# A change to a kernel

A Trainium2 kernel in raw Bass. Each change is traced through the code before it is run; then its result is given, and at the end why.

## The inputs

From the reference program:

~~~python
kernel_name = 'mk_cond_resid_d1_seqx_r2_c37050'
_drawn_inputs = setup_inputs
def setup_inputs(seed: int=0):
    np.random.seed(seed)
    _w = jnp.asarray
    def _rec_inputs():
        import jax
        import jax.numpy as jnp
        _rk = jax.random.key(seed)
        x = 7.22e-05 + 1 * jax.random.normal(jax.random.fold_in(_rk, 1), (8, 512, 1024), jnp.float32)
        _lenS = 512 - jax.random.randint(jax.random.fold_in(_rk, 7), (8,), 0, max(1, 512 // 4) + 1, jnp.int32)
        _lenS2 = 512 - jax.random.randint(jax.random.fold_in(_rk, 8), (8,), 0, max(1, 512 // 4) + 1, jnp.int32)
        cond_2048 = jax.random.bernoulli(jax.random.fold_in(_rk, 11), 0.5063, (8, 1024)).astype(jnp.float32)
        return (x, cond_2048)
    x, cond_2048 = _rec_inputs()
    def _L0_cond_setup():
        import jax, jax.numpy as jnp
        import numpy as np
        NH = 8
        NEG = -1e+30
        key = jax.random.key(seed)
        k1, k2, k3, k4 = jax.random.split(key, 4)
        B, D, T = (4, 512, 1024)
        x = jax.random.normal(k1, (B, D, T), dtype=jnp.float32)
        mask = jax.random.randint(k2, (B, T), 0, 2).astype(jnp.float32)
        lim = float(np.sqrt(6.0 / (D + D)))
        Wq = jax.random.uniform(k3, (D, D), dtype=jnp.float32, minval=-lim, maxval=lim)
        Wo = jax.random.uniform(k4, (D, D), dtype=jnp.float32, minval=-lim, maxval=lim)
        return {'x': x, 'mask': mask, 'Wq': Wq, 'Wo': Wo}
    _L0_cond_all = _L0_cond_setup()
    _L0_cond_in = {k: v for k, v in _L0_cond_all.items() if k in ('Wq', 'Wo')}
    del _L0_cond_all
    return {'x': x, 'cond_2048': cond_2048, 'L0_cond_Wq': _L0_cond_in['Wq'], 'L0_cond_Wo': _L0_cond_in['Wo']}
def setup_inputs(seed=0):
    import zlib
    import numpy as np
    out = dict(_drawn_inputs(seed))
    spreads = {}
    factors = {}
    for name, (base, spread) in spreads.items():
        noise = np.random.default_rng([zlib.crc32(name.encode()), seed]).standard_normal(out[name].shape)
        drawn = base * np.exp(spread * noise) if base else spread * noise
        out[name] = jnp.asarray(drawn.astype(out[name].dtype))
    for name, factor in factors.items():
        out[name] = (out[name] * factor).astype(out[name].dtype)
    return out
~~~

## The kernel

This version passes the check below. Parts that the changes do not touch are left out, as marked.

~~~python
from contextlib import ExitStack
import concourse.bass as bass
from concourse import mybir
F32 = mybir.dt.float32
F32R = mybir.dt.float32r
F16 = mybir.dt.float16
I32 = mybir.dt.int32
ALU = mybir.AluOpType
ACT = mybir.ActivationFunctionType
AX = mybir.AxisListType
P = 128
NB, D, T, NH, DK = 8, 512, 1024, 8, 64
NT = T // P
NC = D // P
NP = NH // 2
# ... lines 16 to 19 left out
SEMS = ["wq", "wo", "mask", "iota", "consts", "counts", "prefix", "ready", "chain",
        "ones", "wq_hi", "wo_hi", "w_lo", "idx",
        "xsum", "xbar_mm", "mh", "ml", "qb_mm", "qb", "qh", "ql", "const", "constd", "xadd",
        "xt_mm", "xh", "xl", "q_mm", "km", "off", "pad", "tq", "th", "z", "tl", "tv_mm", "v",
        "mx_mm", "mx", "mxp", "tb_mm", "nm", "s_mm", "exp", "acc", "pv", "den_mm",
        "den", "num", "rd", "ctx", "sel", "ctx_hi", "ctx_lo", "y_mm", "y", "xm0", "xm1"]
# ... lines 26 to 28 left out
class Eng:
# ... lines 30 to 32 left out
    def wait_ge(self, sem, value):
        if value > self.met.get(sem.name, 0):
            self.e.wait_ge(sem, value)
            self.met[sem.name] = value
class Plan:
    def __init__(self, nc, sb, stack, tag, width, narrow):
        W = self.W = width
        KT = self.KT = -(-W // P)
        KW = self.KW = KT * P
        self.narrow = narrow
        self.rows = [min(P, W - kt * P) for kt in range(KT)]
        self.keys = self.rows[:-1] + [65] if narrow else self.rows
# ... lines 45 to 47 left out
        self.U = 2 * KT
        self.nM = 4 if narrow else 2
        self.nP = 5 if narrow else 4
        self.nV = 3 if narrow else 1
        self.nQ = 2 if narrow else 4
# ... lines 53 to 59 stand in the diff
        self.P4 = [t(f"Plast{i}", [P, W], F32) for i in range(2 if narrow else 0)]
        self.rd = t("rd", [P, W], F32)
        self.cf = t("cf", [P, W], F32)
        self.acc = [t(f"acc{i}", [P, W], F32) for i in range(self.nS)]
        self.xh = t("xh", [P, NC, WX], F32R)
        self.xl = t("xl", [P, NC, WX], F32R)
        if narrow:
            self.ch = t("ctx_h", [P, NP, KW], F32R)
            self.cl = t("ctx_l", [P, NP, KW], F32R)
            self.mh, self.ml = self.xh[:, :, W:WX], self.xl[:, :, W:WX]
        else:
            self.ch, self.cl = self.xh, self.xl
            self.mh = t("xbar_h", [P, NC, 4], F32R)[:, :, :]
            self.ml = t("xbar_l", [P, NC, 4], F32R)[:, :, :]
        self.qb = t("qbar", [P, 2, NP, 4], F32)
        self.V = [t(f"V{i}", [P, KT, P], F32) for i in range(self.nV)]
        self.xs = [t(f"xs{i}", [P, D], F32) for i in range(self.nX)]
        self.xm = [t(f"xm{i}", [P, D], F32) for i in range(2)]
        self.xsum = t("xsum", [P, D], F32)
        self.const = t("const", [P, D], F32) if narrow else None
        self.km = t("km", [P, WX], F32)
# ... lines 81 to 87 left out
        self.mx = t("mx", [P, 2, 2 * NT], F32)
        self.off = t("off", [1, W], F32)
    def slot(self, b, kt):
        if not self.narrow:
            return kt
        return (b % 2) * 5 + kt if kt < 5 else 5 + kt
# ... lines 94 to 97 left out
    def p(self, g, kt, e):
        if self.narrow:
            return self.P4[e] if kt == self.KT - 1 else self.Pb[(8 * g + 2 * kt + e) % self.nP]
        return self.Pb[self.unit(g, kt, e) % self.nP]
    def p_before(self, g, kt, e):
        if self.narrow and kt == self.KT - 1:
            return g - 1, kt, e
        n = 8 if self.narrow else self.U
        g0, k = divmod(n * g + 2 * kt + e - self.nP, n)
        return g0, k // 2, k % 2
    def added(self, g, kt, e):
        return 2 * (self.KT - 1) * g + 2 * (kt - 1) + e + 1
# ... lines 110 to 113 left out
    def plane(self, i, n, lo, hi, rows):
        return self.M[i][rows, n * self.W + lo:n * self.W + hi]
# ... lines 116 to 123 left out
def attention_kernel(nc: bass.Bass, xt: bass.AP, maskp: bass.AP, wqt: bass.AP, wot: bass.AP,
                     wqn: bass.AP, out: bass.AP, narrow: int = NARROW):
    with ExitStack() as ctx:
        def sb(name, shape, dt, stack=ctx):
            return stack.enter_context(nc.sbuf_tensor(name, shape, dt))
        S = {n: ctx.enter_context(nc.semaphore("s_" + n)) for n in SEMS}
        G0 = ctx.enter_context(nc.psum_tensor("G0", [P, 1024], F32))
        G1 = ctx.enter_context(nc.psum_tensor("G1", [P, 1024], F32))
# ... lines 132 to 167 left out
        with ExitStack() as st:
            pn = Plan(nc, sb, st, "n", narrow, True)
        with ExitStack() as st:
            pw = Plan(nc, sb, st, "w", T, False)
# ... lines 172 to 190 left out
        def pe_prepare(e):
# ... lines 192 to 194 left out
            e.matmul(G1[:, 0:64], ones16[:, :], m16[:, :], start=True, stop=True).then_inc(S["prefix"])
        def dve_prepare(e):
# ... lines 197 to 209 left out
            tot = G1[:, 0:64].rearrange("p (b t) -> p b t", b=NB)
# ... lines 211 to 242 left out
        class Pe:
            def __init__(self, e, c):
                self.e, self.w, self.c = e, Eng(e), c
                self.bank = [None, None]
# ... lines 247 to 262 stand in the diff
                self.take(1)
                for k in range(NC):
                    ins = e.matmul(G1[:, 512 + 4 * k:516 + 4 * k], c.xsum[:, k * P:(k + 1) * P], ones[:, 0:4],
                                   start=True, stop=True)
                ins.then_inc(S["xbar_mm"])
                self.bank[1] = (S["ml"], b + 1)
            def q(self, g, f):
                e, w, c = self.e, self.w, self.c
                b, p = divmod(g, NP)
                w.wait_ge(S["xl"], c.KT * (b + 1))
                w.wait_ge(S["ml"], b + 1)
                w.wait_ge(S["w_lo"], 1)
                self.take(f)
                n = 0
                for k in range(NC):
                    for xx, ww in ((c.xh, wq_h), (c.xl, wq_h), (c.xh, wq_l)):
                        ins = e.matmul(G1[:, 512 * f:512 * f + c.HQ], ww[:, k, p * P:(p + 1) * P],
                                       xx[:, k, f * c.HQ:(f + 1) * c.HQ], start=n == 0, stop=n == 11)
                        n += 1
                self.bank[f] = (S["tq"], g + 1)
                if f:
                    ins.then_inc(S["q_mm"])
            def qbar(self, b):
                e, w, c = self.e, self.w, self.c
                w.wait_ge(S["ml"], b + 1)
                w.wait_ge(S["w_lo"], 1)
                self.take(0)
                for p in range(NP):
                    n = 0
                    for k in range(NC):
                        for xx, ww in ((c.mh, wq_h), (c.ml, wq_h), (c.mh, wq_l)):
                            ins = e.matmul(G1[:, 4 * p:4 * p + 4], ww[:, k, p * P:(p + 1) * P], xx[:, k, :],
# ... lines 295 to 297 left out
                self.bank[0] = (S["qb"], b + 1)
            def tv(self, g):
                e, w, c = self.e, self.w, self.c
                w.wait_ge(S["tq"], g + 1)
                self.take(0)
                self.take(1)
                for kt in range(c.KT):
                    ins = e.transpose(G1[0:c.keys[kt], kt * P:(kt + 1) * P],
                                      c.Tq[g % c.nQ][:, kt * P:kt * P + c.keys[kt]], ident[:, :])
                ins.then_inc(S["tv_mm"])
                self.bank = [(S["v"], g + 1)] * 2
            def mx(self, g, kt, h):
                e, w, c = self.e, self.w, self.c
                z, R = c.Z[h], c.rows[kt]
                u = c.unit(g, kt, h)
                w.wait_ge(S["ones"], 1)
                w.wait_ge(S["z"], 2 * g + h + 1)
                w.wait_ge(S["mx"], u)
                w.wait_ge(S["nm"], g)
                for f in range(2):
                    ins = e.matmul(G0[0:R, 512 * f:512 * f + c.HW], z[:, kt * P:kt * P + R],
                                   z[:, f * c.HW:(f + 1) * c.HW], start=True, stop=True)
                ins.then_inc(S["mx_mm"])
            def tb(self, g):
                e, w, c = self.e, self.w, self.c
                w.wait_ge(S["mxp"] if c.narrow else S["mx"], g + 1 if c.narrow else c.U * (g + 1))
                e.transpose(G0[0:c.U, 0:P], c.mx[:, g % 2, 0:c.U], ident[:, :]).then_inc(S["tb_mm"])
            def s(self, g, kt, h):
                e, w, c = self.e, self.w, self.c
                i, R, t = c.buf(g, h), c.rows[kt], c.unit(g, kt, h)
# ... lines 328 to 331 left out
                k0, k1 = kt * P, kt * P + R
                for f in range(2):
                    q0, q1 = f * c.HW, (f + 1) * c.HW
                    e.matmul(E[0:R, 512 * f:512 * f + c.HW], c.plane(i, 1, k0, k1, slice(0, DK + 2)),
                             c.plane(i, 2, q0, q1, slice(0, DK + 2)), start=True, stop=False)
                    ins = e.matmul(E[0:R, 512 * f:512 * f + c.HW], c.A[i][:, k0:k1],
                                   c.plane(i, 0, q0, q1, slice(0, P)), start=False, stop=True)
                ins.then_inc(S["s_mm"])
            def pv(self, g, kt):
                e, w, c = self.e, self.w, self.c
                R = c.keys[kt]
                w.wait_ge(S["exp"], c.unit(g, kt, 1) + 1)
                w.wait_ge(S["v"], g + 1)
                if R == 65:
                    w.wait_ge(S["pad"], 2 * (g // NP + 1))
                if kt == 0 and g:
                    w.wait_ge(S["num"], g)
                for f in range(2):
                    for h in range(2):
                        ins = e.matmul(O[DK * h:DK * (h + 1), 512 * f:512 * f + c.HW],
                                       c.V[g % c.nV][0:R, kt, DK * h:DK * (h + 1)],
                                       c.p(g, kt, h)[0:R, f * c.HW:(f + 1) * c.HW],
                                       start=kt == 0, stop=kt == c.KT - 1)
                ins.then_inc(S["pv"])
            def den(self, g):
                e, w, c = self.e, self.w, self.c
                w.wait_ge(S["acc"], c.added(g, c.KT - 1, 1))
                self.take(0)
                self.take(1)
                for f in range(2):
                    for h in range(2):
                        ins = e.matmul(G1[DK * h:DK * (h + 1), 512 * f:512 * f + c.HW], ones[:, 0:DK],
                                       c.acc[(2 * g + h) % c.nS][:, f * c.HW:(f + 1) * c.HW], start=True, stop=True)
                ins.then_inc(S["den_mm"])
# ... lines 366 to 372 stand in the diff
                    w.wait_ge(S["ql"], b + 1)
                self.take(i)
                m = 0
                for p in range(NP):
                    for cc, ww in ((c.ch, wo_h), (c.cl, wo_h), (c.ch, wo_l)):
                        ins = e.matmul(G1[:, 512 * i:512 * i + D], cc[:, p, kt * P:(kt + 1) * P], ww[:, p, :],
                                       start=m == 0, stop=m == 11)
                        m += 1
                ins.then_inc(S["y_mm"])
                self.bank[i] = (S["y"], c.KT * b + n + 1)
        class Act:
            def __init__(self, e, c):
                self.e, self.w, self.c = e, Eng(e), c
            def weights(self):
                e, w = self.e, self.w
                w.wait_ge(S["wq"], 16)
# ... lines 389 to 398 stand in the diff
                        w.wait_ge(S["y_mm"], c.KT * b)
                part = G1[:, 512 * i:512 * i + D].rearrange("p (c n) -> p c n", c=NC)[:, :, 0:R]
                e.activation(c.xh[:, :, kt * P:kt * P + R], part, ACT.Copy).then_inc(S["xh"])
            def mean(self, b):
                e, w, c = self.e, self.w, self.c
                w.wait_ge(S["xbar_mm"], b + 1)
                if b:
                    w.wait_ge(S["q_mm"], NP * b)
                    if not c.narrow:
                        w.wait_ge(S["qb_mm"], b)
                e.activation(c.mh, G1[:, 512:528].rearrange("p (k n) -> p k n", k=NC), ACT.Copy,
                             scale=1.0 / T).then_inc(S["mh"])
            def qbar(self, b):
# ... lines 412 to 415 left out
                e.activation(c.qb[:, b % 2, :, :], G1[:, 0:16].rearrange("p (k n) -> p k n", k=NP),
                             ACT.Copy).then_inc(S["qb"])
            def qh(self, b):
                e, w, c = self.e, self.w, self.c
                w.wait_ge(S["qb"], NP * (b + 1))
                if b:
                    w.wait_ge(S["y_mm"], c.KT * (b - 1) + 1)
                e.activation(c.ch[:, :, c.W:c.KW], c.qb[:, b % 2, :, 0:1].to_broadcast([P, NP, c.KW - c.W]),
                             ACT.Copy).then_inc(S["qh"])
            def const(self, b):
                e, w, c = self.e, self.w, self.c
                w.wait_ge(S["y_mm"], c.KT * b + 1)
# ... lines 428 to 434 stand in the diff
                if g:
                    w.wait_ge(S["tl"], g)
                    for h in range(2):
                        i = c.buf(g - 1, h)
                        w.wait_ge(S[f"m{i}"], 48 * c.fills(g - 1))
                        w.wait_ge(S[f"a{i}"], 32 * c.fills(g - 1))
                e.activation(c.Th[:, :], c.Tq[g % c.nQ][:, 0:c.W], ACT.Copy).then_inc(S["th"])
            def z(self, g, h):
# ... lines 443 to 446 left out
                part = slice(DK * h, DK * h + DK)
                e.activation(c.Z[h][part, :], c.Tq[g % c.nQ][part, 0:c.W], ACT.Copy).then_inc(S["z"])
            def v(self, g):
                e, w, c = self.e, self.w, self.c
                v, full = c.V[g % c.nV], c.W // P
                w.wait_ge(S["tv_mm"], g + 1)
                if g >= c.nV:
                    w.wait_ge(S["pv"], c.KT * (g - c.nV + 1))
                ins = e.activation(v[:, 0:full, :], G1[:, 0:full * P].rearrange("p (t n) -> p t n", n=P), ACT.Copy)
                if full < c.KT:
                    ins = e.activation(v[0:c.keys[full], full, :], G1[0:c.keys[full], full * P:c.KW], ACT.Copy)
                ins.then_inc(S["v"])
            def nm(self, g):
# ... lines 460 to 464 left out
                e.activation(c.nm[g % 2][:, :], G0[0:c.U, 0:P], ACT.Copy, scale=-1.0).then_inc(S["nm"])
            def exp(self, g, kt, h):
                e, w, c = self.e, self.w, self.c
                t, R = c.unit(g, kt, h), c.rows[kt]
                g0, k0, h0 = c.p_before(g, kt, h)
                if g0 >= 0:
                    w.wait_ge(S["pv"], c.KT * g0 + k0 + 1)
# ... lines 472 to 475 left out
                e.activation(c.halves_sb(c.p(g, kt, h))[0:R], c.halves(E)[0:R], ACT.Exp, scale=SCALE).then_inc(S["exp"])
            def den(self, g):
# ... lines 478 to 483 left out
                e.activation(c.halves_sb(c.rd), c.halves(G1), ACT.Copy).then_inc(S["den"])
            def num(self, g):
                e, w, c = self.e, self.w, self.c
                w.wait_ge(S["pv"], c.KT * (g + 1))
                if g:
                    w.wait_ge(S["ctx_lo"], g)
                e.activation(c.halves_sb(c.cf), c.halves(O), ACT.Copy).then_inc(S["num"])
            def ctx(self, g):
                e, w, c = self.e, self.w, self.c
                b, p = divmod(g, NP)
# ... lines 494 to 497 left out
                if c.narrow and b:
                    w.wait_ge(S["y_mm"], c.KT * b)
                if not c.narrow:
                    w.wait_ge(S["q_mm"], NP * (b + 1))
                e.activation(c.ch[:, p, 0:c.W], c.cf[:, :], ACT.Copy).then_inc(S["ctx_hi"])
        class Dve:
            def __init__(self, e, c):
                self.e, self.w, self.c = e, Eng(e), c
            def begin(self):
                e, c = self.e, self.c
                for i in range(c.nM):
                    e.memset(c.M[i][DK:DK + 2, c.W:2 * c.W + c.KW].bitcast(F32), 1.0)
                e.memset(c.Z[0][DK:P, :].bitcast(F32), 0.0)
                e.memset(c.Z[1][0:DK, :].bitcast(F32), 0.0)
                if c.narrow:
                    e.memset(c.km[:, c.W:], 1.0)
                e.memset(c.mx[:, :, :], 0.0).then_inc(S["ones"])
            def weights(self):
                e, w = self.e, self.w
                w.wait_ge(S["wq_hi"], 1)
                e.tensor_tensor(wq_l[:, :, :], wq_f[:, :, :], wq_h[:, :, :].bitcast(F32),
                                ALU.subtract).then_inc(S["w_lo"])
# ... lines 520 to 529 stand in the diff
            def km(self, b):
                e, c = self.e, self.c
                e.tensor_scalar(c.km[:, 0:c.W], row16[:, 0:c.W], cnt[:, b:b + 1], None, ALU.is_lt).then_inc(S["km"])
            def pad(self, b):
                e, w, c = self.e, self.w, self.c
                for h in range(2):
                    if b:
                        w.wait_ge(S["pv"], c.KT * NP * b)
                        w.wait_ge(S["acc"], c.added(NP * b - 1, c.KT - 1, h))
                    e.tensor_scalar(c.P4[h][DK:DK + 1, :], row16[DK:DK + 1, 0:c.W], cnt[DK:DK + 1, b:b + 1], None,
                                    ALU.is_ge).then_inc(S["pad"])
            def off(self, b):
                e, w, c = self.e, self.w, self.c
                if b:
                    for h in range(2):
                        w.wait_ge(S[f"m{c.buf(NP * b - 1, h)}"], 48 * c.fills(NP * b - 1))
                e.tensor_scalar(c.off[:, :], row16[0:1, 0:c.W], live[:, b:b + 1], NEG, ALU.is_ge,
                                ALU.mult).then_inc(S["off"])
            def tq(self, g):
                e, w, c = self.e, self.w, self.c
                w.wait_ge(S["q_mm"], g + 1)
                w.wait_ge(S["km"], g // NP + 1)
# ... lines 552 to 557 left out
                e.tensor_tensor(c.halves_sb(c.Tq[g % c.nQ]), c.halves_q(G1), c.halves_sb(c.km),
                                ALU.mult).then_inc(S["tq"])
            def qb(self, g):
                e, w, c = self.e, self.w, self.c
                b, p = divmod(g, NP)
# ... lines 563 to 581 left out
            def mx(self, g, kt, h):
                e, w, c = self.e, self.w, self.c
                u, R = c.unit(g, kt, h), c.rows[kt]
                w.wait_ge(S["mx_mm"], u + 1)
                w.wait_ge(S["ones"], 1)
                if g >= 2 and u % c.U == 0:
                    w.wait_ge(S["tb_mm"], g - 1)
                k = h * c.KT + kt
                e.reduce_max(c.mx[0:R, g % 2, k:k + 1], c.halves(G0)[0:R], AX.XY).then_inc(S["mx"])
            def mxp(self, g):
                e, w, c = self.e, self.w, self.c
                w.wait_ge(S["mx"], c.U * (g + 1))
                m = c.mx[:, g % 2, 0:c.U].rearrange("p (h k) -> p h k", h=2)
                e.scalar_tensor_tensor(out=m, in0=drop[:, g // NP, None, 0:c.KT].to_broadcast([P, 2, c.KT]), scalar=-NEG,
                                       in1=m, op0=ALU.mult, op1=ALU.add).then_inc(S["mxp"])
            def rd(self, g, i):
                e, w, c = self.e, self.w, self.c
                n = c.W // 4
                w.wait_ge(S["den"], g + 1)
                e.reciprocal(c.rd[:, i * n:(i + 1) * n], c.rd[:, i * n:(i + 1) * n]).then_inc(S["rd"])
            def ctx(self, g):
                e, w, c = self.e, self.w, self.c
                w.wait_ge(S["rd"], 4 * (g + 1))
                w.wait_ge(S["num"], g + 1)
                e.tensor_tensor(c.cf[:, :], c.cf[:, :], c.rd[:, :], ALU.mult).then_inc(S["ctx"])
# ... lines 607 to 612 left out
            def sel(self, g):
                e, w, c = self.e, self.w, self.c
                b, p = divmod(g, NP)
                w.wait_ge(S["ctx"], g + 1)
                w.wait_ge(S["qb"], b + 1)
                e.tensor_tensor(c.cf[:, :], c.cf[:, :], c.km[:, :], ALU.mult).then_inc(S["sel"])
                e.tensor_scalar(c.rd[:, :], c.km[:, :], -1.0, 1.0, ALU.mult, ALU.add).then_inc(S["sel"])
                w.wait_ge(S["sel"], 3 * g + 2)
                e.scalar_tensor_tensor(out=c.cf[:, :], in0=c.rd[:, :], scalar=c.qb[:, b % 2, p, 0:1], in1=c.cf[:, :],
                                       op0=ALU.mult, op1=ALU.add).then_inc(S["sel"])
            def mean(self, b, i):
                e, w, c = self.e, self.w, self.c
                for k in (0, 1) if i == 1 else (i,):
                    w.wait_ge(S[f"xm{k % 2}"], 16 * (4 * b + k // 2 + 1))
                if i == 1 and b:
                    w.wait_ge(S["xbar_mm"], b)
                if i > 1:
                    w.wait_ge(S["xsum"], 7 * b + i - 1)
                before = c.xm[0] if i == 1 else c.xsum
                e.tensor_tensor(c.xsum[:, :], before[:, :], c.xm[i % 2][:, :], ALU.add).then_inc(S["xsum"])
            def ml(self, b):
                e, w, c = self.e, self.w, self.c
                w.wait_ge(S["mh"], b + 1)
                e.scalar_tensor_tensor(out=c.ml, in0=G1[:, 512:528].rearrange("p (k n) -> p k n", k=NC),
                                       scalar=1.0 / T, in1=c.mh.bitcast(F32), op0=ALU.mult,
# ... lines 638 to 644 stand in the diff
                    w.wait_ge(S["const"], b + 1)
                    w.wait_ge(S[f"x{c.slot(b, kt)}"], 16 * c.use(b, kt))
                e.tensor_tensor(x[:, :], G1[:, 512 * i:512 * i + D], x[:, :], ALU.add).then_inc(S["y"])
            def xadd(self, b, kt):
                e, w, c = self.e, self.w, self.c
                x = c.xs[c.slot(b, kt)]
                w.wait_ge(S["const"], b + 1)
                w.wait_ge(S["constd"], 16 * (b + 1))
                w.wait_ge(S[f"x{c.slot(b, kt)}"], 16 * c.use(b, kt))
                e.tensor_tensor(x[:, :], x[:, :], c.const[:, :], ALU.add).then_inc(S["xadd"])
        class Pool:
# ... lines 656 to 661 left out
            def gather(self, b, kt):
                e, w, c = self.e, self.w, self.c
                s, n = c.slot(b, kt), c.use(b, kt)
                w.wait_ge(S["idx"], 16 * (b + 1))
                if n > 1:
                    w.wait_ge(S[f"o{s}"], 16 * (n - 1))
                e.indirect_dma_start(
                    out=c.xs[s][:, :], out_offset=None, in_=xt,
                    in_offset=bass.IndirectOffsetOnAxis(ap=idx[:, b, kt:kt + 1], axis=0)).then_inc(S[f"x{s}"], 16)
            def store(self, b, kt):
# ... lines 672 to 678 stand in the diff
                    out=out, out_offset=bass.IndirectOffsetOnAxis(ap=idx[:, b, kt:kt + 1], axis=0),
                    in_=c.xs[s][:, :], in_offset=None).then_inc(S[f"o{s}"], 16)
            def acc(self, g, kt, h):
                e, w, c = self.e, self.w, self.c
                t, R, a = c.unit(g, kt, h), c.keys[kt], c.acc[(2 * g + h) % c.nS]
                w.wait_ge(S["exp"], t + 1)
                if R == 65:
                    w.wait_ge(S["pad"], 2 * (g // NP) + h + 1)
# ... lines 687 to 693 left out
                e.tensor_tensor(a[0:R, :], c.p(g, kt, h)[0:R, :], before[0:R, :], ALU.add).then_inc(S["acc"])
            def end(self):
                c = self.c
                for b in (NB - 2, NB - 1):
                    for kt in range(NT):
                        self.w.wait_ge(S[f"o{c.slot(b, kt)}"], 16 * c.use(b, kt))
        class Sp:
# ... lines 701 to 706 left out
            def mean(self, b, i):
                e, w, c = self.e, self.w, self.c
                if i > 1 or b:
                    w.wait_ge(S["xsum"], 7 * b + max(1, i - 2) if i > 1 else 7 * b)
                e.dma_start(c.xm[i % 2][:, :], xt[b * T + i * P:b * T + (i + 1) * P, :]).then_inc(S[f"xm{i % 2}"], 16)
            def const(self, b):
                e, w, c = self.e, self.w, self.c
                w.wait_ge(S["const"], b + 1)
                e.dma_start(c.const[0:DK, :], c.const[DK:P, :]).then_inc(S["constd"], 16)
            def load(self, g, h):
                e, w, c = self.e, self.w, self.c
                i = c.buf(g, h)
                src = slice(DK * h, DK * h + DK)
# ... lines 720 to 723 left out
                if g0 >= 0:
                    w.wait_ge(S["s_mm"], c.unit(g0, c.KT - 1, h) + 1)
                e.dma_start(c.planes(i, slice(0, DK)).bitcast(F32),
                            hi[:, None, :].to_broadcast([DK, 3, c.W])).then_inc(S[f"m{i}"], 16)
                e.dma_start(c.A[i][DK:P, :].bitcast(F32), hi).then_inc(S[f"a{i}"], 16)
                w.wait_ge(S["tl"], g + 1)
                e.dma_start(c.plane(i, 0, 0, c.W, slice(DK, P)).bitcast(F32), lo).then_inc(S[f"m{i}"], 16)
                e.dma_start(c.A[i][0:DK, :].bitcast(F32), lo).then_inc(S[f"a{i}"], 16)
                w.wait_ge(S["off"], g // NP + 1)
                e.dma_start(c.plane(i, 1, 0, c.W, slice(DK + 1, DK + 2)).bitcast(F32),
                            c.off[:, :]).then_inc(S[f"m{i}"], 16)
            def nm(self, g, h):
                e, w, c = self.e, self.w, self.c
                i = c.buf(g, h)
                w.wait_ge(S["nm"], g + 1)
                w.wait_ge(S["ones"], 1)
                if g >= c.nM // 2:
                    w.wait_ge(S["s_mm"], c.unit(g - c.nM // 2, c.KT - 1, h) + 1)
# ... lines 742 to 748 stand in the diff
        def batch(b):
# ... lines 750 to 757 stand in the diff
            u = Pe(e, pn)
            u.mean(0)
            for g in STEPS:
                b, p = divmod(g, NP)
                for j in range(10):
                    of = g + 2 if j >= 8 else g + 1
                    if here(g):
                        u.s(g, j // 2, j % 2)
                    if here(g) and j >= 3 and j % 2:
# ... lines 767 to 791 stand in the diff
            u = Act(e, pn)
            u.weights()
# ... lines 794 to 819 stand in the diff
                        u.ctx(g - 1)
                    if p == 2 and batch(b) and j == 9:
                        u.qh(b)
        def dve_narrow(e):
            u = Dve(e, pn)
            u.begin()
            u.weights()
            for i in range(1, NT):
                u.mean(0, i)
            u.km(0)
            u.off(0)
            for g in STEPS:
# ... lines 832 to 886 stand in the diff
                u.gather(0, kt)
            for g in STEPS:
                b, p = divmod(g, NP)
# ... lines 890 to 903 stand in the diff
                        u.order(b + 2, j)
            u.end()
        def sp_narrow(e):
            u = Sp(e, pn)
            u.mean(0, 0)
            u.mean(0, 1)
            u.idx(0)
            for i in range(2, NT):
                u.mean(0, i)
            u.idx(1)
            for i in range(2):
                u.mean(1, i)
            for g in STEPS:
                b, p = divmod(g, NP)
                if p == 1 and batch(b - 1):
                    u.const(b - 1)
                if p == 0 and b > 0 and batch(b + 1):
                    u.idx(b + 1)
                for h in range(2):
                    if here(g + 1):
                        u.nm(g + 1, h)
                for h in range(2):
                    if here(g + 2):
                        u.load(g + 2, h)
                if p == 1 and b >= 0 and batch(b + 2):
                    u.mean(b + 2, 0)
                    u.mean(b + 2, 1)
                if p == 2 and batch(b + 2):
                    u.mean(b + 2, 2)
                    u.mean(b + 2, 3)
                if p == 3 and batch(b + 2):
                    u.mean(b + 2, 4)
                    u.mean(b + 2, 5)
                if p == 0 and b >= 0 and batch(b + 1):
                    u.mean(b + 1, 6)
                    u.mean(b + 1, 7)
        def pe_wide(e):
            u = Pe(e, pw)
            for b in range(NB):
                u.mean(b)
# ... lines 944 to 949 left out
                for g in range(NP * b, NP * b + NP):
                    u.tv(g)
                    for k in range(pw.U):
                        u.mx(g, k // 2, k % 2)
# ... lines 954 to 961 left out
        def act_wide(e):
            u = Act(e, pw)
            u.weights()
            for b in range(NB):
                u.mean(b)
# ... lines 967 to 981 left out
        def dve_wide(e):
            u = Dve(e, pw)
            u.begin()
            u.weights()
            for b in range(NB):
                for i in range(1, NT):
                    u.mean(b, i)
                u.ml(b)
                for kt in range(NT):
                    u.x(b, kt)
                u.km(b)
                u.off(b)
                for g in range(NP * b, NP * b + NP):
                    u.tq(g)
                for g in range(NP * b, NP * b + NP):
                    u.tl(g)
                    for k in range(pw.U):
                        u.mx(g, k // 2, k % 2)
                    for i in range(4):
                        u.rd(g, i)
# ... lines 1002 to 1006 left out
        def pool_wide(e):
            u = Pool(e, pw)
            for b in range(NB):
                for tt in range(NT):
                    u.order(b, tt)
                for kt in range(NT):
                    u.gather(b, kt)
                for g in range(NP * b, NP * b + NP):
                    for kt in range(1, NT):
# ... lines 1016 to 1022 stand in the diff
            for b in range(NB):
                u.idx(b)
                for i in range(NT):
                    u.mean(b, i)
# ... lines 1027 to 1100 left out
~~~

## The check

Each version is built for the chip and then run in the instruction-level simulator with its race detector on. The run must end, and the outputs must be finite and agree with the reference within bounds. A version can fail by a data race, a semaphore race, a deadlock, NaN or inf, wrong values, a read of memory that it has not written, or a refusal by the build. The simulator fills memory that was never written with NaN and refuses most reads of bytes that still belong to an earlier tile. The race detector takes semaphore waits and drains, with what follows from them, as order. Queue order serves between TensorE's matmuls and transposes, except in the row-tile case below; on another engine it does not order a compute instruction's write after an earlier compute instruction's read, whatever the distance. It also counts as data races, when nothing orders them, two engines on one PSUM bank and 32-partition quadrant, reads included; two matmuls from different row tiles of one tiling mode into one bank and quadrant; and two Pool instructions in which different Q7 cores both read or both write the same 16 partitions, the cores being counted from each operand's start partition. A wait on an engine's compute instruction covers its earlier compute instructions. Most reads of SBUF or PSUM bytes last written under another tensor's name are refused, padding included.

## Change 1, to the kernel above

~~~diff
--- before.py
+++ after.py
@@ -53,7 +53,7 @@
         self.nS = 4 if narrow else 2
         self.nX = 13 if narrow else 8
         self.last = range(KT, NT)
-        self.y_order = [KT - 1] + list(range(KT - 1))
+        self.tiles = [KT - 1] + list(range(KT - 1))
         def t(name, shape, dt):
             return sb(f"{tag}_{name}", shape, dt, stack)
         self.Pb = [t(f"P{i}", [P, W], F32) for i in range(self.nP)]
@@ -247,16 +247,17 @@
             def take(self, i):
                 if self.bank[i] is not None:
                     self.w.wait_ge(*self.bank[i])
-            def x(self, b, kt):
-                e, w, c = self.e, self.w, self.c
-                s, R, i = c.slot(b, kt), c.rows[kt], kt % 2
+            def x(self, b, n):
+                e, w, c = self.e, self.w, self.c
+                kt, i = c.tiles[n], n % 2
+                s, R = c.slot(b, kt), c.rows[kt]
                 w.wait_ge(S[f"x{s}"], 16 * c.use(b, kt))
                 self.take(i)
                 for k in range(NC):
                     ins = e.transpose(G1[:, 512 * i + k * P:512 * i + k * P + R], c.xs[s][0:R, k * P:(k + 1) * P],
                                       ident[0:R, 0:R])
                 ins.then_inc(S["xt_mm"])
-                self.bank[i] = (S["xl"], c.KT * b + kt + 1)
+                self.bank[i] = (S["xl"], c.KT * b + n + 1)
             def mean(self, b):
                 e, w, c = self.e, self.w, self.c
                 w.wait_ge(S["xsum"], 7 * (b + 1))
@@ -366,7 +367,7 @@
                 self.bank = [(S["den"], g + 1)] * 2
             def y(self, b, n):
                 e, w, c = self.e, self.w, self.c
-                kt, i = c.y_order[n], n % 2
+                kt, i = c.tiles[n], (n + 1) % 2
                 w.wait_ge(S["ctx_lo"], NP * (b + 1))
                 w.wait_ge(S["w_lo"], 2)
                 if c.narrow:
@@ -389,10 +390,11 @@
                 e.activation(wq_h[:, :, :], wq_f[:, :, :], ACT.Copy).then_inc(S["wq_hi"])
                 w.wait_ge(S["wo"], 16)
                 e.activation(wo_h[:, :, :], wo_f[:, :, :], ACT.Copy).then_inc(S["wo_hi"])
-            def x(self, b, kt):
-                e, w, c = self.e, self.w, self.c
-                R, i = c.rows[kt], kt % 2
-                w.wait_ge(S["xt_mm"], c.KT * b + kt + 1)
+            def x(self, b, n):
+                e, w, c = self.e, self.w, self.c
+                kt, i = c.tiles[n], n % 2
+                R = c.rows[kt]
+                w.wait_ge(S["xt_mm"], c.KT * b + n + 1)
                 if b:
                     w.wait_ge(S["q_mm"], NP * b)
                     if not c.narrow:
@@ -428,7 +430,7 @@
                 if b:
                     w.wait_ge(S["constd"], 16 * b)
                     w.wait_ge(S["xadd"], len(c.last) * b)
-                e.activation(c.const[DK:P, :], G1[DK:P, 0:D], ACT.Copy).then_inc(S["const"])
+                e.activation(c.const[DK:P, :], G1[DK:P, 512:512 + D], ACT.Copy).then_inc(S["const"])
             def th(self, g):
                 e, w, c = self.e, self.w, self.c
                 w.wait_ge(S["tq"], g + 1)
@@ -520,10 +522,11 @@
                 w.wait_ge(S["wo_hi"], 1)
                 e.tensor_tensor(wo_l[:, :, :], wo_f[:, :, :], wo_h[:, :, :].bitcast(F32),
                                 ALU.subtract).then_inc(S["w_lo"])
-            def x(self, b, kt):
-                e, w, c = self.e, self.w, self.c
-                R, i = c.rows[kt], kt % 2
-                w.wait_ge(S["xh"], c.KT * b + kt + 1)
+            def x(self, b, n):
+                e, w, c = self.e, self.w, self.c
+                kt, i = c.tiles[n], n % 2
+                R = c.rows[kt]
+                w.wait_ge(S["xh"], c.KT * b + n + 1)
                 part = G1[:, 512 * i:512 * i + D].rearrange("p (c n) -> p c n", c=NC)[:, :, 0:R]
                 e.tensor_tensor(c.xl[:, :, kt * P:kt * P + R], part, c.xh[:, :, kt * P:kt * P + R].bitcast(F32),
                                 ALU.subtract).then_inc(S["xl"])
@@ -638,7 +641,7 @@
                                        op1=ALU.subtract).then_inc(S["ml"])
             def y(self, b, n):
                 e, w, c = self.e, self.w, self.c
-                kt, i = c.y_order[n], n % 2
+                kt, i = c.tiles[n], (n + 1) % 2
                 x = c.xs[c.slot(b, kt)]
                 w.wait_ge(S["y_mm"], c.KT * b + n + 1)
                 if n == 0 and c.narrow:
@@ -672,7 +675,7 @@
                 e, w, c = self.e, self.w, self.c
                 s = c.slot(b, kt)
                 if kt < c.KT:
-                    w.wait_ge(S["y"], c.KT * b + c.y_order.index(kt) + 1)
+                    w.wait_ge(S["y"], c.KT * b + c.tiles.index(kt) + 1)
                 else:
                     w.wait_ge(S["xadd"], len(c.last) * b + kt - c.KT + 1)
                 e.indirect_dma_start(
@@ -742,7 +745,6 @@
                 e.dma_start(c.plane(i, 2, 0, c.KW, slice(DK, DK + 1)).bitcast(F32),
                             c.nm[g % 2][h * c.KT:(h + 1) * c.KT, :].bitcast(F32)).then_inc(S[f"nmd{i}"], 16)
         MX = [(2,), (3,), (4,), (5,), (6, 7), (8,), (9,), (), (0,), (1,)]
-        XT = [(0, 1), (2,), (3,), (4,), (), (), (), (), (), ()]
         STEPS = range(-2, NG + 3)
         def here(g):
             return 0 <= g < NG
@@ -750,8 +752,14 @@
             return 0 <= b < NB
         def y_unit(g, j):
             b, p = divmod(g, NP)
-            n = j - 8 if p == 0 else j + 2 if p == 1 else -1
-            return (b - 1, n) if batch(b - 1) and 0 <= n < 5 else None
+            n = {9: 0}.get(j, -1) if p == 0 else {0: 1, 1: 2, 3: 3, 5: 4}.get(j, -1) if p == 1 else -1
+            return (b - 1, n) if batch(b - 1) and n >= 0 else None
+        def x_units(g, j):
+            b, p = divmod(g, NP)
+            of = {8: (0,), 9: (1,)}.get(j, ()) if p == 1 else {0: (2, 3), 1: (4,)}.get(j, ()) if p == 2 else ()
+            if g == -2:
+                of = {0: (0, 1), 1: (2, 3), 2: (4,)}.get(j, ())
+            return [(b + 1, n) for n in of if batch(b + 1) and g >= -2]
         def ago(g, j):
             return (g, j - 1) if j else (g - 1, 9)
         def pe_narrow(e):
@@ -767,25 +775,24 @@
                         u.pv(g, (j - 3) // 2)
                     if here(g - 1) and j == 1:
                         u.pv(g - 1, 4)
+                    if here(g + 2) and j == 8:
+                        u.tv(g + 2)
                     for k in MX[j][:1]:
                         if here(of):
                             u.mx(of, k // 2, k % 2)
                     if here(g + 1) and j == 7:
                         u.tb(g + 1)
-                    if p == 2 and batch(b + 1):
-                        for kt in XT[j]:
-                            u.x(b + 1, kt)
-                    if y_unit(g, j):
-                        u.y(*y_unit(g, j))
-                    if here(g - 1) and j == 3:
+                    if here(g - 1) and j == 2:
                         u.den(g - 1)
-                    if here(g + 2) and j in (4, 5):
-                        u.q(g + 2, j - 4)
+                    if here(g + 2) and j in (4, 6):
+                        u.q(g + 2, j // 2 - 2)
                     for k in MX[j][1:]:
                         if here(of):
                             u.mx(of, k // 2, k % 2)
-                    if here(g + 2) and j == 7:
-                        u.tv(g + 2)
+                    if y_unit(g, j):
+                        u.y(*y_unit(g, j))
+                    for x in x_units(g, j):
+                        u.x(*x)
                     if p == 1 and b >= 0 and batch(b + 1) and j == 9:
                         u.mean(b + 1)
         def act_narrow(e):
@@ -794,26 +801,25 @@
             for g in STEPS:
                 b, p = divmod(g, NP)
                 for j in range(10):
-                    if p == 2 and batch(b + 1):
-                        if j == 0:
-                            u.mean(b + 1)
-                        for kt in XT[j - 1]:
-                            u.x(b + 1, kt)
-                    if here(g - 1) and j == 4:
+                    if here(g + 2) and j == 9:
+                        u.v(g + 2)
+                    for x in x_units(*ago(g, j)):
+                        u.x(*x)
+                    if p == 2 and batch(b + 1) and j == 0:
+                        u.mean(b + 1)
+                    if here(g - 1) and j == 3:
                         u.den(g - 1)
                     if here(g + 1) and j == 8:
                         u.nm(g + 1)
-                    if here(g + 2) and j == 7:
+                    if here(g + 2) and j == 8:
                         u.z(g + 2, 1)
-                    if here(g + 2) and j == 8:
-                        u.v(g + 2)
                     if y_unit(*ago(g, j)) == (b - 1, 0):
                         u.const(b - 1)
                     if here(g):
                         u.exp(g, j // 2, j % 2)
                     if here(g - 1) and j == 2:
                         u.num(g - 1)
-                    if here(g + 2) and j == 6:
+                    if here(g + 2) and j == 7:
                         u.z(g + 2, 0)
                         u.th(g + 2)
                     if here(g - 1) and j == 6:
@@ -832,55 +838,57 @@
                 b, p = divmod(g, NP)
                 for j in range(10):
                     of = g + 2 if j >= 8 else g + 1
-                    if here(g + 2) and j == 6:
+                    if here(g + 2) and j == 7:
                         u.tq(g + 2)
-                    if here(g + 2) and j == 7:
+                    if here(g + 2) and j == 8:
                         u.tl(g + 2)
                         u.qb(g + 2)
                     if y_unit(*ago(g, j)):
                         u.y(*y_unit(*ago(g, j)))
-                    if p == 2 and batch(b + 1):
-                        if j == 0:
-                            u.ml(b + 1)
-                        for kt in XT[j - 1]:
-                            u.x(b + 1, kt)
-                    for k in MX[j]:
+                    for x in x_units(*ago(g, j)):
+                        u.x(*x)
+                    if p == 2 and batch(b + 1) and j == 0:
+                        u.ml(b + 1)
+                    if here(g - 1) and j == 5:
+                        u.rd(g - 1, 2)
+                    for k in MX[j][:1]:
+                        if here(of):
+                            u.mx(of, k // 2, k % 2)
+                    if here(g - 1) and j in (3, 4, 5):
+                        u.rd(g - 1, (0, 1, 3)[j - 3])
+                    for k in MX[j][1:]:
                         if here(of):
                             u.mx(of, k // 2, k % 2)
                     if here(g + 1) and j == 6:
                         u.mxp(g + 1)
-                    if p == 0 and batch(b) and j == 3:
-                        u.pad(b)
-                    if p == 2 and b >= 0 and batch(b + 1) and j == 4:
-                        u.km(b + 1)
-                        u.off(b + 1)
-                    if here(g - 1) and j in (4, 5):
-                        u.rd(g - 1, 2 * (j - 4))
-                        u.rd(g - 1, 2 * (j - 4) + 1)
                     if here(g - 1) and j == 6:
                         u.ctx(g - 1)
                     if here(g - 1) and j == 7:
                         u.ctx_lo(g - 1)
+                    if p == 0 and batch(b) and j == 2:
+                        u.pad(b)
+                    if p == 2 and b >= 0 and batch(b + 1) and j == 6:
+                        u.km(b + 1)
+                    if p == 2 and b >= 0 and batch(b + 1) and j == 8:
+                        u.off(b + 1)
                     if p == 3 and batch(b) and j == 0:
                         u.ql(b)
-                    if p == 2 and batch(b + 2) and j == 8:
+                    if p == 2 and batch(b + 2) and j == 9:
                         u.mean(b + 2, 1)
-                    if p == 3 and batch(b + 2) and j in (2, 8):
-                        u.mean(b + 2, 2 + (j == 8))
-                    if p == 0 and b >= 0 and batch(b + 1) and j in (2, 7):
-                        u.mean(b + 1, 4 + (j == 7))
-                    if p == 1 and b >= 0 and batch(b + 1) and j in (7, 8):
-                        u.mean(b + 1, 6 + (j == 8))
-                    if p == 1 and batch(b - 1) and j in (6, 9):
-                        u.xadd(b - 1, 5 + (j == 9))
-                    if p == 2 and batch(b - 1) and j == 1:
-                        u.xadd(b - 1, 7)
+                    if p == 3 and batch(b + 2) and j in (1, 9):
+                        u.mean(b + 2, 2 + (j == 9))
+                    if p == 0 and b >= 0 and batch(b + 1) and j in (1, 8):
+                        u.mean(b + 1, 4 + (j == 8))
+                    if p == 1 and b >= 0 and batch(b + 1) and j in (1, 3):
+                        u.mean(b + 1, 6 + (j == 3))
+                    if p == 1 and batch(b - 1) and j in (7, 8, 9):
+                        u.xadd(b - 1, j - 2)
         def pool_narrow(e):
             u = Pool(e, pn)
             for tt in range(NT):
                 u.order(0, tt)
-            for kt in range(5):
-                u.gather(0, kt)
+            for n in range(5):
+                u.gather(0, pn.tiles[n])
             for tt in range(NT):
                 u.order(1, tt)
             for kt in range(5, NT):
@@ -890,14 +898,14 @@
                 for j in range(10):
                     if here(g) and j >= 2:
                         u.acc(g, j // 2, j % 2)
-                    if p == 1 and batch(b - 1) and 1 <= j <= 5:
-                        u.store(b - 1, pn.y_order[j - 1])
-                    if p == 1 and b >= 0 and batch(b + 1) and j >= 5:
-                        u.gather(b + 1, j - 5)
-                    if p == 1 and batch(b - 1) and j in (7, 9):
-                        u.store(b - 1, 5 + (j == 9))
-                    if p == 2 and batch(b - 1) and j == 2:
-                        u.store(b - 1, 7)
+                    if p == 1 and batch(b - 1) and j in (1, 2, 3, 5, 7):
+                        u.store(b - 1, pn.tiles[(1, 2, 3, 5, 7).index(j)])
+                    if p == 1 and b >= 0 and batch(b + 1) and j in (4, 5, 6, 8, 9):
+                        u.gather(b + 1, pn.tiles[(4, 5, 6, 8, 9).index(j)])
+                    if p == 1 and batch(b - 1) and j == 9:
+                        u.store(b - 1, 5)
+                    if p == 2 and batch(b - 1) and j in (0, 2):
+                        u.store(b - 1, 6 + j // 2)
                     if p == 2 and 0 < b < NB and j >= 7:
                         u.gather(b, j - 2)
                     if p == 3 and b >= 0 and batch(b + 2) and j <= 7:
@@ -1016,7 +1024,7 @@
                         u.acc(g, kt, 0)
                         u.acc(g, kt, 1)
                 for n in range(NT):
-                    u.store(b, pw.y_order[n])
+                    u.store(b, pw.tiles[n])
             u.end()
         def sp_wide(e):
             u = Sp(e, pw)
~~~

### Trace

1. The hunks in order:
 - `y_order` becomes `tiles` = [4,0,1,2,3] narrow, [7,0..6] wide.
 - Pe.x, Act.x and Dve.x take a position `n`, with bank `n % 2` of G1 and counts `KT*b+n+1`.
 - Pe.y and Dve.y use bank `(n + 1) % 2`. Act.const reads G1 columns 512:1024.
 - Pool.store uses `tiles.index`.
 - `XT` goes; `x_units` comes; `y_unit` moves to p=0 j=9 and p=1 j=0,1,3,5.
 - PE: tv j=8, den j=2, q j=4,6, with y and x last. ACT: v j=9, den j=3, z/th j=7, z1 j=8. DVE: tq j=7, tl/qb j=8; rd, pad, km, off, mean and xadd move.
 - Pool: new store and gather positions, and `tiles` order in the first gathers. Wide: store by `tiles`.

2. Counts of x. For b+1, PE issues n=0 at p=1 j=8, n=1 at j=9, n=2,3 at p=2 j=0, n=4 at j=1. ACT and DVE follow through `ago`, in the same order, so `S["xl"]` reaches 5(b+1)+n+1 after tile `tiles[n]`. q waits for the full `c.KT * (b + 1)`, so tile order does not matter there. At start, `g == -2` gives (0,1),(2,3),(4). `ago(-2, 0)` is (-3,9), which would name n=1, but `g >= -2` empties it. Each unit is issued once per engine.

3. Can xh be overwritten while q still reads it? ACT x(b+1,0) comes at step 4b+1, j=9, and waits `S["q_mm"], NP * b` with its own b, that is 4(b+1). The last q, of group 4b+3, is issued in that same step at j=4 and j=6, before x at j=8. The wait is both sufficient and reachable. Dve.x writes xl after `S["xh"]`, so it inherits this order.

4. G1 through step p=1. y n=0 (p=0, j=9) uses bank 1 after tv left `(S["v"], g+1)`; ACT issues v first at j=9. y n=1 at j=0 uses bank 0, n=2 at j=1 bank 1. den at j=2 takes both: it needs `y` of n=1 (DVE j=1) and n=2 (DVE at the head of j=2). y n=3 at j=3 takes bank 0 after ACT den, which heads j=3. q half 0 at j=4 takes bank 0 after DVE y n=3, first work of j=4. y n=4 at j=5 uses bank 1; q half 1 at j=6 waits for DVE y n=4 at the head of j=6. tq is at DVE j=7, tv at PE j=8. No wait points at work queued behind its own waiter.

5. Does const still read tile 4's product? n=0 now uses bank (0+1)%2=1, and const reads `G1[DK:P, 512:512 + D]`. Dve.y n=0 waits `S["const"], b + 1` before reading that bank, so the two readers never share it. y n=2, next in bank 1, waits for y n=0. The collision listed in the Trainium skill's PSUM page, reads included, is therefore excluded.

6. G1 around x and mean. At p=1 j=8, x n=0 takes bank 0 on v; ACT v(g+2) heads j=9 and needs only earlier PE work plus tv. ACT x n=0 follows v. At j=9, x n=1 fills bank 1; then PE mean takes bank 1 and waits for xl of n=1, supplied by DVE at p=2 j=0. Could DVE be stuck before that? Its j=9 work is mx, whose matmul PE issued before x, and xadd(b-1,7), which needs constd and its gathered tile. Neither needs PE mean. ACT at p=2 j=0 runs x n=1, then mean; DVE runs x n=1, then ml. PE x n=3 waits on `ml`, which then arrives. x n=4 waits for xl of n=2 (DVE j=1), and den at j=2 for xl of n=4 (DVE head of j=2). No cycle.

7. The start: PE mean(0) sets bank 1 to `ml` 1. x(0,1) waits for it; ACT mean and DVE ml are issued at g=-2 j=0. x(0,2) and x(0,3) wait for DVE j=1, x(0,4) for DVE j=2, q(0,0) at j=4 for DVE j=3. Closed.

8. Slots. Store positions for tiles 4,0,1,2,3 are j=1,2,3,5,7, after DVE y at j=0,1,2,4,6. Gathers of the same tiles for b+1 come at j=4,5,6,8,9 and wait `o{s}`, always after the matching store. PE reads tile 3 at p=2 j=1, gathered at p=1 j=9. That gather stands behind acc(g,4,1), hence exp(g,4,1), hence s(g,4,1), which opens PE j=9 ahead of mean. No cycle. Stores 5, 6, 7 (p=1 j=9, p=2 j=0,2) follow xadd at j=7,8,9 and precede the gathers at p=2 j>=7.

9. Does y finish before ctx overwrites `ch`? ACT ctx of group 4b at step 4b+1, j=6 waits `S["y_mm"], c.KT * b`; y n=4 is at PE j=5 and needs nothing from that ctx. ctx_lo's own lines are left out; its DVE place is j=7.

10. Moved DVE work. tq(4b+4) at j=7 needs km(b+1), issued at j=6. Is km's overwrite ordered after tq(4b+3), which reads km on the same queue? tl's waits are left out, but DVE has by then waited for xl's source `xh` of n=0: PE's tv waited on `tq`, v on tv_mm, x on v, and ACT x on that. DVE's wait on `xh` therefore covers tq(4b+3). off(b+1) at j=8 waits for loads of group 4b+3, issued in SP step p=1; load(4b+4) waits for off, and nothing before off on DVE needs that load.

11. pad at p=0 j=2 waits pv up to the previous batch, issued by PE at j=1, and acc from the prior step. rd quarters run 0,1,2,3 at j=3,4,5,5; ctx at j=6 waits `4 * (g + 1)`. ACT den at j=3 precedes rd in need. mean(b+1,6) and 7 at p=1 j=1,3 need the loads that SP issued in p=0, which need xsum from DVE p=0 j=1 and j=8. SP's load(g+2) before them needs s of PE p=0 j=9. No loop.

12. z and mx: z(g+2,0) is at ACT j=7 after exp, z(g+2,1) is at j=8 after nm(g+1). PE mx k=0 at j=8 and k=1 at j=9 wait for those and for nm, whose tb is at PE j=7. DVE tl at j=8 follows ACT th at j=7. Consistent.

13. End and wide. Steps run to g=34: y(7,0) at g=32, the rest at g=33, xadd at g=33, stores 6 and 7 at g=34. In the wide path tiles[0]=7 only changes order; banks are tracked by `bank`, and DVE issues ml before x. The wide x loops of PE and ACT are left out.

14. No failing access appears. The riskiest is ACT const reading bank 1 next to the y units; `w.wait_ge(S["const"], b + 1)` in Dve.y closes it together with `take`. The forecast is a pass, with the residue in left-out waits.

Verdict before the run: it passes the check (chance of passing: 82 in 100).

### Result

The version passed the check.

## Why change 1 passed

A near version deadlocked:

~~~text
DeadlockException: Deadlock detected!
simulate(): machine quiescent with 49 timeline(s) still parked — deadlock:
  core 0 I-14173: parked on SemWait { wait: SyncWait { sync_type: semaphore, id: 125, ant_name: Some("s_xt_mm"), wait_mode: sem_ge_imm, wait_value: Some(6), wait_reg: None }, receive_overhead_ns: 4 }
  core 0 I-18709: parked on SemWait { wait: SyncWait { sync_type: semaphore, id: 126, ant_name: Some("s_xh"), wait_mode: sem_ge_imm, wait_value: Some(6), wait_reg: None }, receive_overhead_ns: 7 }
[cut]
~~~

From that version to this one:

~~~diff
--- before.py
+++ after.py
@@ -368,5 +368,5 @@
             def y(self, b, n):
                 e, w, c = self.e, self.w, self.c
-                kt, i = c.tiles[n], n % 2
+                kt, i = c.tiles[n], (n + 1) % 2
                 w.wait_ge(S["ctx_lo"], NP * (b + 1))
                 w.wait_ge(S["w_lo"], 2)
@@ -431,5 +431,5 @@
                     w.wait_ge(S["constd"], 16 * b)
                     w.wait_ge(S["xadd"], len(c.last) * b)
-                e.activation(c.const[DK:P, :], G1[DK:P, 0:D], ACT.Copy).then_inc(S["const"])
+                e.activation(c.const[DK:P, :], G1[DK:P, 512:512 + D], ACT.Copy).then_inc(S["const"])
             def th(self, g):
                 e, w, c = self.e, self.w, self.c
@@ -642,5 +642,5 @@
             def y(self, b, n):
                 e, w, c = self.e, self.w, self.c
-                kt, i = c.tiles[n], n % 2
+                kt, i = c.tiles[n], (n + 1) % 2
                 x = c.xs[c.slot(b, kt)]
                 w.wait_ge(S["y_mm"], c.KT * b + n + 1)
@@ -802,4 +802,6 @@
                 b, p = divmod(g, NP)
                 for j in range(10):
+                    if here(g + 2) and j == 9:
+                        u.v(g + 2)
                     for x in x_units(*ago(g, j)):
                         u.x(*x)
@@ -812,6 +814,4 @@
                     if here(g + 2) and j == 8:
                         u.z(g + 2, 1)
-                    if here(g + 2) and j == 9:
-                        u.v(g + 2)
                     if y_unit(*ago(g, j)) == (b - 1, 0):
                         u.const(b - 1)
@@ -846,8 +846,8 @@
                     if y_unit(*ago(g, j)):
                         u.y(*y_unit(*ago(g, j)))
+                    for x in x_units(*ago(g, j)):
+                        u.x(*x)
                     if p == 2 and batch(b + 1) and j == 0:
                         u.ml(b + 1)
-                    for x in x_units(*ago(g, j)):
-                        u.x(*x)
                     if here(g - 1) and j == 5:
                         u.rd(g - 1, 2)
~~~

The tightest place is PE `x` n=0 at p=1, j=8. In the same j, `tv` has just set `self.bank = [(S["v"], g + 1)] * 2`, so `take(0)` makes `x` wait for ACT's `v`. In the passing version ACT's j=9 opens with `u.v(g + 2)`, ahead of `for x in x_units(*ago(g, j))`. That `v` needs only `tv_mm` and earlier `pv`, so it runs, frees the bank, and the transposes follow.

The near version had the `x` loop first and `u.v(g + 2)` later in j=9. At g=1, ACT `x(1, 0)` waits `c.KT * b + n + 1` = 6 on `s_xt_mm`. PE `x(1, 0)` waits for `S["v"]` to reach 4, from `v(3)`, queued behind ACT's own wait. The message prints that wait for 6, and `s_xh` at 6 is DVE `x(1, 0)` waiting on ACT. PE's parked instruction falls in the cut part, but the printed code fixes that third side: only PE `x(1, 0)` can bring `s_xt_mm` to 6, and its `take(0)` waits for that `v`.

The deciding rule comes from the code: an engine's stream is in order, so an instruction must not wait, directly or through another engine, on work queued behind it on its own engine. The cycle is in the semaphores, so it would hang on a chip as well (not run).

The trace in hindsight. Step 6 decided it: "ACT v(g+2) heads j=9" and "ACT x n=0 follows v", which is the order the near version lacked. The diff's other moves undo two cycles that the near version would have met later: DVE `ml` ahead of `x` n=1, whose `xl` PE `mean` needs before `ml` can run (step 6), and `y` n=4 in bank 0, where `take` would wait for a `tq` that needs q half 1, queued behind that `y` on PE (step 4). One item in that step is wrong: for DVE, "Its j=9 work is mx, whose matmul PE issued before x, and xadd(b-1,7)" leaves out `x(b+1, 0)`, which DVE also issues at j=9; it needs ACT's `x(b+1, 0)`, not PE `mean`, so the conclusion stands. Steps 9 and 10 rest partly on left-out lines (`ctx_lo`, `tl`), step 11 on the left-out origin of `g0` in `load`, and step 13 leaves the wide PE and ACT loops open. The pass settles the doubts of steps 9, 10 and 11 for the simulator only.

To carry over. When a change moves units between in-order engine queues, find for each PSUM bank handover the instruction that frees the bank, and check that its engine issues it before anything that waits on the bank's next user.
